# A change to a kernel

A Trainium2 kernel in raw Bass. Each change is traced through the code before it is run; then its result is given, and at the end why.

## The inputs

The reference program's inputs, by name, type and shape:

~~~text
L0_attn_target: float32 [1, 2048, 128]
L0_attn_w_qkv: float32 [128, 384]
L0_attn_w_proj: float32 [128, 128]
L0_attn_b_proj: float32 [128]
L0_attn_ln_gamma: float32 [128]
L0_attn_ln_beta: float32 [128]
L0_ffn_cn_w1: float32 [128, 128]
L0_ffn_cn_b1: float32 [128]
L0_ffn_cn_w2: float32 [128, 64]
L0_ffn_cn_b2: float32 [64]
L0_ffn_cn_w3: float32 [64, 32]
L0_ffn_cn_b3: float32 [32]
L0_ffn_cn_w4: float32 [32, 1]
L0_ffn_cn_b4: float32 [1]
L0_ffn_gc_w1: float32 [128, 64]
L0_ffn_gc_b1: float32 [64]
L0_ffn_gc_w2: float32 [64, 32]
L0_ffn_gc_b2: float32 [32]
L0_ffn_gc_w3: float32 [32, 1]
L0_ffn_gc_b3: float32 [1]
L0_ffn_adaptive_range: float32 [1]
L1_attn_w_qkv: float32 [128, 384]
L1_attn_b_qkv: float32 [384]
L1_attn_a_q: float32 [8, 16]
L1_attn_b_q: float32 [16, 8]
L1_attn_a_v: float32 [8, 16]
L1_attn_b_v: float32 [16, 8]
L1_attn_w_proj: float32 [128, 128]
L1_attn_b_proj: float32 [128]
L1_ffn_router: float32 [128, 8]
L1_ffn_experts_gate: float32 [8, 128, 64]
L1_ffn_experts_up: float32 [8, 128, 64]
L1_ffn_experts_down: float32 [8, 64, 128]
L1_ffn_shared_gate: float32 [128, 128]
L1_ffn_shared_up: float32 [128, 128]
L1_ffn_shared_down: float32 [128, 128]
~~~

## The kernel

This version passes the check below. Parts that the changes do not touch are left out, as marked.

~~~python
import itertools
import math
import numpy as np
import concourse.bass as bass
from concourse import mybir
# ... lines 6 to 11 stand in the diff
P = 128
N = 2048
CW = 512
NC = N // CW
TW = 128
NT = N // TW
TPC = CW // TW
# ... lines 19 to 22 left out
HEADS = 16
HD = P // HEADS
# ... lines 25 to 29 left out
HALF = 64
MAXROW = 32
LOWEST = -3.0e38
# ... lines 33 to 39 stand in the diff
ED = 64
GROUPS = EXPERTS // 2 + 1
def chunk(t, c):
    return t[:, c * CW:(c + 1) * CW]
def tile(t, i):
    return t[:, i * TW:(i + 1) * TW]
class Names:
    def __init__(self, nc, stack, prefix):
        self.nc, self.stack, self.prefix = nc, stack, prefix
    def sem(self, name):
        return self.stack.enter_context(self.nc.semaphore(f"{self.prefix}_{name}"))
    def sb(self, name, shape, dt):
        return self.stack.enter_context(self.nc.sbuf_tensor(f"{self.prefix}_{name}", shape, dt))
    def dram(self, name, shape, dt):
        return self.nc.dram_tensor(f"{self.prefix}_{name}", shape, dt, kind="Internal").ap()
class Constants:
    EARLY = ("cn_w1", "cn_w2", "cn_w3", "cn_w4", "gc_w1", "gc_w2", "gc_w3", "cn_b1", "cn_b2", "cn_b3", "cn_b4",
             "gc_b1", "gc_b2", "gc_b3", "arange")
    LORA = ("aqT", "bq", "avT", "bv", "wqT1", "wvT1", "bq1", "bv1", "wproj1", "bproj1")
    LATE = ("wqkv0", "wproj0", "bproj0", "gamma", "beta", "wqkv1", "bk1", "router", "s_gate", "s_up", "s_down")
# ... lines 60 to 68 stand in the diff
        k["row_of"] = n.sb("row_of", [32, TPC, TW], fp32)
# ... lines 70 to 73 left out
        k["id32"] = n.sb("id32", [P, 32], bf16)
# ... lines 75 to 81 stand in the diff
        k["spread"] = n.sb("spread", [HALF, SUB, HEADS, HD], fp32)
        k["maxparts"] = n.sb("maxparts", [P, TPC, P], bf16)
# ... lines 84 to 95 stand in the diff
        for c in range(NC):
            sp.dma_start(chunk(k["x"], c), chunk(dram["x"], c)).then_inc(self.x_in[c], 16)
        for name in self.EARLY:
            sp.dma_start(k[name][:, :], dram[name]).then_inc(self.early_in, 16)
        for name in self.LORA:
            whole = k[name][:, :, :] if len(dram[name].shape) == 3 else k[name][:, :]
# ... lines 102 to 110 stand in the diff
        for half, whole in (("ident_h", "identb"), ("hide_q", "mask_q")):
            for j in range(2):
# ... lines 113 to 119 stand in the diff
        for b, sign in enumerate((1.0, -1.0, -1.0, 1.0)):
# ... lines 121 to 130 left out
        nc.vector.memset(k["v_op"][:, :, :, HD:HD + 1], 1.0).then_inc(self.filled, 1)
# ... lines 132 to 188 left out
    def __init__(self, nc, n, ps, k):
        self.nc, self.ps, self.k = nc, ps, k
        self.std = k["std"]
        self.centre_ready, self.centred, self.squared = n.sem("centre_ready"), n.sem("centred"), n.sem("squared")
        self.var_ready, self.std_ready, self.inverted = n.sem("var_ready"), n.sem("std_ready"), n.sem("inverted")
        self.spread, self.out = n.sem("spread"), n.sem("out")
    def pe_centre(self, pe, i, c, src, bank):
        pe.matmul(self.ps[:, bank, :], self.k["centre_of"][:, :], chunk(src, c), start=True, stop=True)\
            .then_inc(self.centre_ready, 1)
    def pe_var(self, pe, i, c, bank, apart=False):
        pe.wait_ge(self.squared, NC * i + c + 1)
        if not apart:
            pe.wait_ge(self.centred, NC * i + c + 1)
        for u in range(TPC):
            mm = pe.matmul(self.ps[0:32, bank, 0:TW], self.k["var_of"][:, u, :], tile(self.k["sq"], TPC * c + u),
                           start=(u == 0), stop=(u == TPC - 1))
        mm.then_inc(self.var_ready, 1)
    def pe_spread(self, pe, i, c, bank):
        pe.wait_ge(self.inverted, NC * i + c + 1)
        for u in range(TPC):
            mm = pe.matmul(tile(self.ps[:, bank, :], u), self.k["row_of"][:, u, :], self.std[:, c, :],
                           start=True, stop=True, skip_group_check=True)
        mm.then_inc(self.spread, 1)
    def dve_centre(self, dve, i, c, bank, squared_here=False):
        dve.wait_ge(self.centre_ready, NC * i + c + 1)
        if not squared_here:
            dve.wait_ge(self.squared, NC * i + c + 1)
        self.nc.vector.tensor_copy(chunk(self.k["cen"], c), self.ps[:, bank, :])\
            .then_inc(self.centred, 1)
# ... lines 218 to 220 left out
        self.nc.vector.tensor_tensor(chunk(self.k["sq"], c), cen, cen, ALU.mult).then_inc(self.squared, 1)
    def dve_invert(self, dve, i, c):
        dve.wait_ge(self.std_ready, NC * i + c + 1)
        self.nc.vector.reciprocal(self.std[:, c, :], self.std[:, c, :]).then_inc(self.inverted, 1)
    def dve_norm(self, dve, i, c, dst, bank):
        dve.wait_ge(self.spread, NC * i + c + 1)
        self.nc.vector.tensor_tensor(chunk(dst, c), chunk(self.k["cen"], c), self.ps[:, bank, :], ALU.mult)\
            .then_inc(self.out, 1)
# ... lines 229 to 236 left out
    def act_square(self, act, i, c, bank):
        act.wait_ge(self.centre_ready, NC * i + c + 1)
        self.nc.scalar.activation(chunk(self.k["sq"], c), self.ps[:, bank, :], ACT.Square).then_inc(self.squared, 1)
    def act_root(self, act, i, c, bank):
        act.wait_ge(self.var_ready, NC * i + c + 1)
        self.nc.scalar.activation(self.std[:, c, :], self.ps[0:32, bank, 0:TW], ACT.Sqrt, bias=self.k["eps"][0:32, 0:1])\
            .then_inc(self.std_ready, 1)
class Coupled:
    SUMS, GLOBAL, LORA = 7, 7, 6
    def __init__(self, nc, n, ps, k, norm, ln, x_done, earlier):
        first = earlier is None
        self.nc, self.ps, self.k, self.norm, self.ln, self.x_done, self.first = nc, ps, k, norm, ln, x_done, first
        self.xn, self.x = k["xn"], k["x"]
        self.h1, self.h2, self.h3 = k["h1"], k["h2"], k["h3"]
        self.th, self.base, self.step, self.turned = k["th"], k["base"], k["step"], k["turned"]
# ... lines 252 to 270 left out
        self.use = 0 if earlier is None else 1
# ... lines 272 to 282 left out
        ps, k, xn = self.ps, self.k, self.xn
# ... lines 284 to 359 left out
    def sp(self, sp):
# ... lines 361 to 369 left out
    def act(self, act):
        nc, ps, k = self.nc, self.ps, self.k
# ... lines 372 to 389 left out
        if self.first:
            act.wait_ge(k["constants"].early_in, Constants.EARLY_IN)
# ... lines 392 to 397 stand in the diff
            if s > self.start:
# ... lines 399 to 449 left out
        nc, ps, k = self.nc, self.ps, self.k
# ... lines 451 to 453 left out
            nc.vector.scalar_tensor_tensor(out=k["bd"][name][:, :], in0=ps[:, self.LORA, P * b:P * b + P],
                                           scalar=LORA_SCALE, in1=k["ident"][:, :], op0=ALU.mult, op1=ALU.add)\
                .then_inc(self.bd_ready, 1)
    def dve_weights(self, dve):
        nc, ps, k = self.nc, self.ps, self.k
# ... lines 459 to 467 left out
    def dve(self, dve):
        nc, ps, k = self.nc, self.ps, self.k
# ... lines 470 to 476 left out
        nc.vector.tensor_scalar(u[:, 1:2], u[:, 1:2], u[:, 2:3], BASE_COUPLING, ALU.mult, ALU.add).then_inc(self.scal, 1)
# ... lines 478 to 481 left out
        for s in range(self.start, self.end):
# ... lines 483 to 497 left out
                self.dve_constant(dve, s, c)
# ... lines 499 to 552 stand in the diff
                mm = pe.transpose(turn[0:3 * EXPERTS, TW * t:TW * t + TW],
                                  k["parts"][:, 2 * TPC * r + t, :, :].rearrange("p a e -> p (a e)"), k["identb"][:, :])
            mm.then_inc(self.turned, 1)
        def coefficients(i):
            c, g = steps[i]
            if c % 2 == 0 and g == 0:
                pe.wait_ge(self.coef_ready, c // 2 + 1)
            pe.wait_ge(self.hid_ready, i)
            pe.matmul(ps[:, self.BC, :], k["pick"][:, g, :, :].rearrange("p a e -> p (a e)"),
# ... lines 562 to 650 stand in the diff
        def link(ins):
            self.links += 1
            ins.then_inc(self.chain, 1)
# ... lines 654 to 660 stand in the diff
                                    ALU.subtract).then_inc(self.lg_ready, 1)
        def probabilities(r):
            tiles = slice(2 * TPC * r, 2 * TPC * r + 2 * TPC)
            dve.wait_ge(self.exped, r + 1)
            link(nc.vector.tensor_reduce(rsum[:, tiles, 0], pr[:, tiles, :], AX.X, ALU.add))
            link(nc.vector.reciprocal(rsum[:, tiles, :], rsum[:, tiles, :]))
            link(nc.vector.tensor_tensor(pr[:, tiles, :], pr[:, tiles, :],
                                         rsum[:, tiles, :].to_broadcast([P, 2 * TPC, EXPERTS]), ALU.mult))
        def best(r, rank_no):
# ... lines 670 to 680 left out
        def split(r):
# ... lines 682 to 687 left out
            nc.vector.tensor_copy(parts[:, tiles, 1, :], sc[:, tiles, :]).then_inc(self.parted, 1)
# ... lines 689 to 700 stand in the diff
            dve.wait_ge(self.silued, i + 1)
            if i >= 2:
                dve.wait_ge(self.down_done, i - 1)
# ... lines 704 to 752 stand in the diff
                best(1, 0)
            elif i == 7:
# ... lines 755 to 774 stand in the diff
# ... lines 775 to 783 left out
        self.steps = list(self.step_no)
# ... lines 785 to 804 left out
    def with_ends(self, order):
        last = max(i for i, o in enumerate(order) if o[0] == "fill")
# ... lines 807 to 809 left out
        out, steps, done = order[:last + 1], 0, 0
# ... lines 811 to 848 left out
        maxed, turned, begun = {}, {}, set()
# ... lines 850 to 886 left out
class Attention:
    ST, SUM, MX = 3, 3, 4
    def __init__(self, nc, n, ps, k, causal, lora, weights, wproj, bproj, into, out_done, done, norm, ln, end_bank, earlier):
        self.nc, self.ps, self.k, self.causal, self.lora = nc, ps, k, causal, lora
        self.plan = Plan(causal)
        self.NP = 12 if causal else 8
        self.weights, self.wproj, self.bproj, self.into, self.out_done = weights, wproj, bproj, into, out_done
        self.done, self.norm, self.ln, self.end_bank = done, norm, ln, end_bank
        self.xn, self.num = k["xn"], k["cen"]
# ... lines 896 to 940 left out
        for bank, w in ((k_bank, 1), (q_bank, 0)):
# ... lines 942 to 959 left out
        for i, bank, w in ((2 * c, k_bank, 1), (2 * c + 1, q_bank, 0)):
# ... lines 961 to 981 left out
        for i, bank, w in ((2 * c, k_bank, 1), (2 * c + 1, q_bank, 0)):
# ... lines 983 to 1046 left out
        bank, half = self.end_bank + c, piece % 2
# ... lines 1048 to 1073 left out
        bank = self.end_bank + c
# ... lines 1075 to 1082 left out
        ps, k, plan, causal, ST, SUM, MX, NP = self.ps, self.k, self.plan, self.causal, self.ST, self.SUM, self.MX, self.NP
# ... lines 1084 to 1199 left out
    def pe_shares(self, pe, c, bank):
        pe.wait_ge(self.inverted, c + 1)
        if self.causal and c == 0:
            pe.wait_ge(self.k["constants"].cleared, Constants.ALL_CLEARED)
        w = CW // SUB
        for t in range(SUB):
            mm = pe.matmul(self.ps[:, bank, w * t:w * t + w], self.k["spread"][:, t, :, :].rearrange("p h d -> p (h d)"),
                           self.k["den"][:, c, :], start=True, stop=True, skip_group_check=True)
        mm.then_inc(self.spread, 1)
    def pe_project(self, pe, c, bank):
        pe.wait_ge(self.normed, c + 1)
        pe.matmul(self.ps[:, bank, :], self.wproj, chunk(self.num, c), start=True, stop=True).then_inc(self.projected, 1)
    def dve_invert(self, dve, c):
        dve.wait_ge(self.shares_in[c], self.shares_loaded)
        self.nc.vector.reciprocal(self.k["den"][:, c, :], self.k["den"][:, c, :]).then_inc(self.inverted, 1)
# ... lines 1215 to 1222 left out
        nc, ps, k, plan, ST, SUM, NP = self.nc, self.ps, self.k, self.plan, self.ST, self.SUM, self.NP
        prob, q_max, sums = k["prob"], k["q_max"], k["sums"]
# ... lines 1225 to 1259 left out
        nc, ps, k, plan, MX = self.nc, self.ps, self.k, self.plan, self.MX
# ... lines 1261 to 1295 left out
        hi, mid, lo = (rows[:, :, :, MAXROW + p] for p in range(3))
# ... lines 1297 to 1308 left out
        filled, turned, done = -1, -1, 0
# ... lines 1310 to 1324 left out
    def sp(self, sp):
        k, plan, causal = self.k, self.plan, self.causal
        q_all, k_all, part, sums, den = (k[name] for name in ("q_all", "k_all", "part", "sums", "den"))
# ... lines 1328 to 1363 left out
        def load_sums(c):
            cols = slice(CW * c, CW * c + CW)
            for a in range(2):
                sp.wait_ge(self.sums_sent[a], 16 * 4 * (PAIRS // 2) * (c + 1))
            sp.dma_start(den[:, c, :], self.sums_dram[:, HD, cols].rearrange("h (s t) -> h s t", s=SUB))\
                .then_inc(self.shares_in[c], 16)
            sp.dma_start(chunk(self.num, c), self.sums_dram[:, 0:HD, cols]).then_inc(self.shares_in[c], 16)
        if causal:
            sp.wait_ge(k["constants"].cleared, Constants.ROWS_CLEARED)
        for i in range(2 * NC):
            send_parts(i)
            if causal and i == 1:
                sp.wait_ge(self.parts_sent[0], 16 * 2)
                load_group(0)
        if causal:
            sp.wait_ge(self.parts_sent[1], 16 * 2)
            load_group(1)
        else:
            sp.wait_ge(self.parts_sent[0], 16 * 2 * NC)
            for g in (1, 2, 3):
                load_group(g)
        for m in range(plan.count):
            send_sums(m)
            if causal and m in (PAIRS, 2 * PAIRS):
# ... lines 1388 to 1393 stand in the diff
            if m % PAIRS == PAIRS - 1:
                load_sums(m // PAIRS)
def macaron(nc, dram, out):
    with ExitStack() as stack:
        n = Names(nc, stack, "m")
        ps = stack.enter_context(nc.psum_tensor("ps", [P, 8, CW], fp32))
# ... lines 1400 to 1405 stand in the diff
        k["prob"] = prob[:, :].rearrange("p (b n) -> p b n", b=12)
        k["th"], k["base"], k["step"] = (prob[:, N * b:N * b + N] for b in range(3))
        words = part[:, :].bitcast(fp32)
# ... lines 1409 to 1419 stand in the diff
        k["coefT"] = prob[0:3 * EXPERTS, 6 * CW:8 * CW].bitcast(bf16)
# ... lines 1421 to 1426 left out
        x_done, att_done, stored = n.sem("x_done"), n.sem("att_done"), n.sem("stored")
        k["std"] = n.sb("std", [32, NC, TW], fp32)
        norm, norm_m = Norm(nc, Names(nc, stack, "n"), ps, k), Norm(nc, Names(nc, stack, "nm"), ps, k)
        LN_M = 0
        LN_A, LN_B, LN_C, LN_D, LN_E, LN_F = range(6)
        ffn_a = Coupled(nc, Names(nc, stack, "af"), ps, k, norm, LN_A, x_done, None)
        wqkv0, wqkv1 = k["wqkv0"], k["wqkv1"]
        att_b = Attention(nc, Names(nc, stack, "ba"), ps, k, True, False,
# ... lines 1435 to 1446 stand in the diff
                constants.sp(sp)
                ffn_a.sp(sp)
                constants.sp_halves(sp)
                att_b.sp(sp)
# ... lines 1451 to 1457 stand in the diff
            def _(pool):
                constants.pool(pool)
# ... lines 1460 to 1468 stand in the diff
                    for _ in range(count):
                        pe.matmul(ps[:, 2, :], k["identb"][:, :], k["maxparts"][:, :, :].rearrange("p q r -> p (q r)"),
                                  start=True, stop=True)
                pe.wait_ge(constants.filled, 3)
                pe.wait_ge(constants.made, Constants.CENTRE_MADE)
                for c in range(NC):
                    pe.wait_ge(constants.x_in[c], 16)
# ... lines 1476 to 1478 left out
                pe.wait_ge(constants.made, Constants.ROWS_MADE)
# ... lines 1480 to 1540 left out
                norm.pe_spread(pe, LN_D, 0, NC)
# ... lines 1542 to 1567 stand in the diff
                for c in range(NC):
# ... lines 1569 to 1580 left out
                def ffn_end(ffn, ln, bank):
# ... lines 1582 to 1632 left out
                ffn_c.dve_total(dve, 2)
# ... lines 1634 to 1651 stand in the diff
                norm.dve_norm(dve, LN_F, 0, xn, 5)
# ... lines 1653 to 1660 stand in the diff
                    col = (ACT.Sqrt, ACT.Gelu, ACT.Exp).index(function)
                    nc.scalar.activation(k["warm"][:, col:col + 1], k["eps"][:, :], function)
                act.wait_ge(constants.filled, 3)
# ... lines 1664 to 1670 left out
                def ffn_end(ln, bank, then):
# ... lines 1672 to 1674 left out
                    norm.act_root(act, ln, 0, NC - bank)
# ... lines 1676 to 1682 stand in the diff
                    att_b.act_middle(act, c)
# ... lines 1684 to 1701 left out
                for t in range(8 + NC - 1):
                    for c in range(NC):
                        if 0 <= t - c < 8:
# ... lines 1705 to 1720 stand in the diff
                att_e.act_build(act, 0)
                att_e.act_build(act, 1)
                att_e.act_loop(act)
# ... lines 1724 to 1731 stand in the diff
    z = {"x": f["L0_attn_target"][0].T}
# ... lines 1733 to 1765 left out
    dram = {name: nc.dram_tensor(f"in_{name}", a.shape, mybir.dt.from_np(a.dtype), kind="ExternalInput").ap()
            for name, a in arrays.items()}
# ... lines 1768 to 1771 left out
~~~

## The check

Each version is built for the chip and then run in the instruction-level simulator with its race detector on. The run must end, and the outputs must be finite and agree with the reference within bounds. A version can fail by a data race, a semaphore race, a deadlock, NaN or inf, wrong values, a read of memory that it has not written, or a refusal by the build. The simulator fills memory that was never written with NaN and refuses most reads of bytes that still belong to an earlier tile.

## Change 1, to the kernel above

~~~diff
--- before.py
+++ after.py
@@ -6,6 +6,7 @@
 from contextlib import ExitStack
 fp32 = mybir.dt.float32
 bf16 = mybir.dt.bfloat16
+fp32r = mybir.dt.float32r
 ALU = mybir.AluOpType
 ACT = mybir.ActivationFunctionType
 AX = mybir.AxisListType
@@ -33,7 +34,7 @@
 Q_ROWS = {0: (0, 8, 16), 1: (24, 40), 2: (48,)}
 K_ROWS = {0: (0, 24, 48), 1: (8, 40), 2: (16,)}
 SUB = HALF // HEADS
-VC, VW = 32, 16
+VC, VW = 32, HD + 1
 HALF_CW = CW // 2
 TWO_ONES = float(np.array([0x3F803F80], np.uint32).view(np.float32)[0])
 EXPERTS = 8
@@ -60,9 +61,12 @@
     def __init__(self, nc, n, dram, k):
         self.nc, self.dram, self.k = nc, dram, k
         for name in self.EARLY + self.LORA + self.LATE:
-            k[name] = n.sb(name, list(dram[name].shape), fp32)
-        k["e_gate"] = n.sb("e_gate", [P, EXPERTS, ED], fp32)
-        k["e_up"] = n.sb("e_up", [P, EXPERTS, ED], fp32)
+            if name not in ("aqT", "avT"):
+                k[name] = n.sb(name, list(dram[name].shape), fp32)
+        for b, name in enumerate(("aqT", "avT")):
+            k[name] = k["sums"][:, b, :].rearrange("p (u r) -> p u r", u=2)
+        k["e_parts"] = n.sb("e_parts", [P, 2, 2, EXPERTS * ED], fp32r)
+        k["x_parts"] = n.sb("x_parts", [P, 2, 2, CW], fp32r)
         k["e_down"] = n.sb("e_down", [P, EXPERTS // 2, P], fp32)
         k["centre_of"] = n.sb("centre_of", [P, P], fp32)
         k["var_of"] = n.sb("var_of", [P, TPC, 32], fp32)
@@ -75,7 +79,7 @@
         k["select"] = n.sb("select", [P, 2, 3, 2, P], bf16)
         k["max_ones"] = n.sb("max_ones", [P, 1], fp32)
         k["mask_q"] = n.sb("mask_q", [P, 2 * TW], bf16)
-        k["hidden"] = n.sb("hidden", [P, 2, 2, 2 * TW], bf16)
+        k["hidden"] = k["sq"][:, 0:CW].bitcast(bf16).rearrange("p (u j w) -> p u j w", u=2, j=2)
         k["ident_h"] = n.sb("ident_h", [P, 2, TW], bf16)
         k["hide_q"] = n.sb("hide_q", [P, 2, TW], bf16)
         k["pick"] = n.sb("pick", [3 * EXPERTS, EXPERTS // 2, 2, ED], bf16)
@@ -84,12 +88,13 @@
         k["q_all"] = n.sb("q_all", [P, PAIRS, N], bf16)
         k["k_all"] = n.sb("k_all", [P, PAIRS, N], bf16)
         k["v_op"] = n.sb("v_op", [P, NT, HEADS, VW], fp32)
-        k["bd"] = {name: n.sb("bd" + name, [P, P], fp32) for name in "qv"}
+        k["bd"] = {name: tile(k["sq"], b) for b, name in enumerate("qv")}
         k["wl"] = {name: n.sb("wl" + name, [P, P], fp32) for name in "qv"}
         k["bias_q"], k["bias_v"], k["bias_o"] = (n.sb(name, [P, 1], fp32) for name in ("bias_q", "bias_v", "bias_o"))
         self.x_in = [n.sem(f"x_in{c}") for c in range(NC)]
         self.early_in, self.lora_in, self.late_in = n.sem("early_in"), n.sem("lora_in"), n.sem("late_in")
         self.filled, self.made, self.cleared = n.sem("filled"), n.sem("made"), n.sem("cleared")
+        self.e_split = n.sem("e_split")
     CENTRE_MADE, ROWS_MADE, IDENT_MADE, CLEARED = 2, 2, 3, 6
     def sp(self, sp):
         k, dram = self.k, self.dram
@@ -102,9 +107,20 @@
             sp.dma_start(whole, dram[name]).then_inc(self.lora_in, 16)
         for name in self.LATE:
             sp.dma_start(k[name][:, :], dram[name]).then_inc(self.late_in, 16)
-        for name in ("e_gate", "e_up"):
-            sp.dma_start(k[name][:, :, :], dram[name].rearrange("e h d -> h e d")).then_inc(self.late_in, 16)
         sp.dma_start(k["e_down"][:, :, :], dram["e_down"].rearrange("(g e) d h -> (e d) g h", e=2)).then_inc(self.late_in, 16)
+    def sp_experts(self, sp):
+        for w, name in enumerate(("e_gate", "e_up")):
+            sp.dma_start(self.k["e_raw"][:, w, :].rearrange("p (e d) -> p e d", e=EXPERTS),
+                         self.dram[name].rearrange("e h d -> h e d")).then_inc(self.early_in, 16)
+    def pool_experts(self, pool):
+        k = self.k
+        pool.wait_ge(self.early_in, self.EARLY_IN + 32)
+        for w in range(2):
+            hi, lo = (k["e_parts"][:, w, t, :] for t in range(2))
+            pool.tensor_copy(hi, k["e_raw"][:, w, :]).then_inc(self.e_split, 1)
+            pool.wait_ge(self.e_split, 2 * w + 1)
+            pool.tensor_tensor(lo, k["e_raw"][:, w, :], hi, ALU.subtract).then_inc(self.e_split, 1)
+    E_SPLIT = 4
     def sp_halves(self, sp):
         k = self.k
         sp.wait_ge(self.made, self.IDENT_MADE)
@@ -113,7 +129,7 @@
                 for h in range(2):
                     sp.dma_start(k[half][HALF * j:HALF * j + HALF, h, :], k[whole][HALF * h:HALF * h + HALF, -TW:])\
                         .then_inc(self.late_in, 16)
-    EARLY_IN, LORA_IN, LATE_IN = 16 * len(EARLY), 16 * len(LORA), 16 * (len(LATE) + 3 + 8)
+    EARLY_IN, LORA_IN, LATE_IN = 16 * len(EARLY), 16 * len(LORA), 16 * (len(LATE) + 1 + 8)
     def dve(self, dve):
         nc, k = self.nc, self.k
         nc.vector.memset(k["eps"][:, :], EPS)
@@ -392,6 +408,8 @@
         nc.scalar.activation(self.hb4[:, :], k["cn_b4"][:, :], ACT.Copy, scale=0.5).then_inc(self.halves, 1)
         nc.scalar.activation(self.ghb3[:, :], k["gc_b3"][:, :], ACT.Copy, scale=0.5).then_inc(self.halves, 1)
         act.wait_ge(self.halves, 2 * self.use + 2)
+        if not self.first:
+            act.wait_ge(k["constants"].e_split, Constants.E_SPLIT)
         for s in range(self.start, self.end):
             h1(s, 0)
             h1(s, 1)
@@ -499,54 +517,78 @@
             self.dve_update(dve, s, 0)
             self.dve_update(dve, s, 1)
 class Experts:
-    def __init__(self, nc, n, ps, k, norm, ln, next_ln):
-        self.nc, self.ps, self.k, self.norm, self.ln, self.next_ln = nc, ps, k, norm, ln, next_ln
+    def __init__(self, nc, n, ps, k, norm, ln, next_ln, before, earlier):
+        self.nc, self.ps, self.k, self.norm, self.ln, self.next_ln, self.before = nc, ps, k, norm, ln, next_ln, before
         self.xn, self.x = k["xn"], k["x"]
         self.routed, self.lg_ready, self.chain, self.exped = n.sem("routed"), n.sem("lg_ready"), n.sem("chain"), n.sem("exped")
         self.parted, self.turned, self.coef_ready = n.sem("parted"), n.sem("turned"), n.sem("coef_ready")
         self.gate_done, self.up_done, self.silued = n.sem("gate_done"), n.sem("up_done"), n.sem("silued")
         self.gated, self.bc_done, self.hid_ready = n.sem("gated"), n.sem("bc_done"), n.sem("hid_ready")
         self.down_done, self.added = n.sem("down_done"), n.sem("added")
-        self.steps = [(c, GROUPS - 1) for c in range(NC)] + [(c, g) for c in range(NC) for g in range(GROUPS - 1)]
+        self.x_split = n.sem("x_split") if earlier is None else earlier.x_split
+        self.x_base = 0 if earlier is None else 2 * NC
+        shared = [(c, GROUPS - 1) for c in range(NC)]
+        routed = [(c, g) for c in range(NC) for g in range(GROUPS - 1)]
+        first = NC if before is None else NC - 1
+        self.steps = shared[:first] + routed[:GROUPS - 1] + shared[first:] + routed[GROUPS - 1:]
+        self.begin = first
+        self.routed_no = {i: r for r, i in enumerate(i for i, (c, g) in enumerate(self.steps) if g < GROUPS - 1)}
+        self.ends = [i for i, (c, g) in enumerate(self.steps) if g >= GROUPS - 2]
         self.links = 0
-    BC, TURN, DOWN = 4, 5, 6
+    BC, TURN, DOWN, SPARE = 4, 5, 6, 7
     def unit(self, i):
-        c, g = self.steps[i]
-        return c if g == GROUPS - 1 else NC + c
-    def pe(self, pe, spread_late, before=None):
-        ps, k, xn, steps = self.ps, self.k, self.xn, self.steps
+        return sum(1 for e in self.ends if e < i)
+    def finished(self, c):
+        return self.unit(self.steps.index((c, GROUPS - 2))) + 1
+    def pe(self, pe):
+        ps, k, xn, steps, before, norm = self.ps, self.k, self.xn, self.steps, self.before, self.norm
         turn = ps[:, self.TURN, :].bitcast(bf16)
+        last = NC - 1
         def router(r):
-            pe.wait_ge(self.norm.out, NC * self.ln + 2 * r + 2)
+            pe.wait_ge(norm.out, NC * self.ln + 2 * r + 2)
+            bank = self.TURN if r == 0 else self.SPARE
             for t in range(2 * TPC * r, 2 * TPC * r + 2 * TPC):
-                mm = pe.matmul(ps[:, self.TURN - r, EXPERTS * t:EXPERTS * t + EXPERTS], tile(xn, t), k["router"][:, :],
+                mm = pe.matmul(ps[:, bank, EXPERTS * t:EXPERTS * t + EXPERTS], tile(xn, t), k["router"][:, :],
                                start=True, stop=True, skip_group_check=True)
             mm.then_inc(self.routed, 1)
         def gate_up(i):
             c, g = steps[i]
-            if i < NC:
-                pe.wait_ge(self.norm.out, NC * self.ln + c + 1)
+            shared = g == GROUPS - 1
+            if shared:
+                pe.wait_ge(norm.out, NC * self.ln + c + 1)
+                if before is None and i < 2:
+                    pe.wait_ge(norm.std_ready, NC * self.ln + i + 3)
+            elif g == 0:
+                pe.wait_ge(self.x_split, self.x_base + 2 * c + 2)
             if i >= 2:
                 pe.wait_ge(self.silued, i - 1)
-                pe.wait_ge(self.hid_ready, i - 1)
-            shared = g == GROUPS - 1
-            wg = k["s_gate"][:, :] if shared else k["e_gate"][:, 2 * g:2 * g + 2, :].rearrange("p e d -> p (e d)")
-            wu = k["s_up"][:, :] if shared else k["e_up"][:, 2 * g:2 * g + 2, :].rearrange("p e d -> p (e d)")
-            pe.matmul(ps[:, i % 2, :], wg, chunk(xn, c), start=True, stop=True).then_inc(self.gate_done, 1)
-            pe.matmul(ps[:, 2 + i % 2, :], wu, chunk(xn, c), start=True, stop=True).then_inc(self.up_done, 1)
+                if i - 2 in self.routed_no:
+                    pe.wait_ge(self.gated, self.routed_no[i - 2] + 1)
+                else:
+                    pe.wait_ge(self.hid_ready, i - 1)
+            if shared:
+                pe.matmul(ps[:, i % 2, :], k["s_gate"][:, :], chunk(xn, c), start=True, stop=True).then_inc(self.gate_done, 1)
+                pe.matmul(ps[:, 2 + i % 2, :], k["s_up"][:, :], chunk(xn, c), start=True, stop=True).then_inc(self.up_done, 1)
+                return
+            x_hi, x_lo = (k["x_parts"][:, c % 2, t, :] for t in range(2))
+            for w, bank, done in ((0, i % 2, self.gate_done), (1, 2 + i % 2, self.up_done)):
+                w_hi, w_lo = (k["e_parts"][:, w, t, P * g:P * g + P] for t in range(2))
+                pe.matmul(ps[:, bank, :], w_hi, x_hi, start=True, stop=False)
+                pe.matmul(ps[:, bank, :], w_hi, x_lo, start=False, stop=False)
+                pe.matmul(ps[:, bank, :], w_lo, x_hi, start=False, stop=True).then_inc(done, 1)
         def down(i):
             c, g = steps[i]
             m = self.unit(i)
             shared = g == GROUPS - 1
-            if (shared or g == 0) and m >= 2:
-                pe.wait_ge(self.added, m - 1)
+            if (shared or g == 0) and m >= 1:
+                pe.wait_ge(self.added, m)
             pe.wait_ge(self.hid_ready, i + 1)
             wd = k["s_down"][:, :] if shared else k["e_down"][:, g, :]
-            pe.matmul(ps[:, self.DOWN + m % 2, :], wd, k["hid"][:, i % 2, :], start=(shared or g == 0),
+            pe.matmul(ps[:, self.DOWN, :], wd, k["hid"][:, i % 2, :], start=(shared or g == 0),
                       stop=(shared or g == GROUPS - 2)).then_inc(self.down_done, 1)
         def transposes(r):
             pe.wait_ge(self.parted, 3 * r + 3)
-            pe.wait_ge(self.lg_ready, 2)
+            pe.wait_ge(self.lg_ready, 1)
             if r > 0:
                 pe.wait_ge(self.coef_ready, r)
             for t in range(2 * TPC):
@@ -562,89 +604,114 @@
                       chunk(k["coefT"], c), start=True, stop=True).then_inc(self.bc_done, 1)
         pe.wait_ge(k["constants"].late_in, Constants.LATE_IN)
         pe.wait_ge(k["constants"].cleared, Constants.ALL_CLEARED)
+        pe.wait_ge(k["constants"].e_split, Constants.E_SPLIT)
+        gate_up(0)
         router(0)
-        if spread_late:
-            for c in (2, 3):
-                self.norm.pe_spread(pe, self.ln, c, NC + c)
-        if before is not None:
-            before.pe_shares(pe, NC - 1, self.BC)
-        gate_up(0)
-        if before is not None:
-            before.pe_project(pe, NC - 1, self.BC)
-        gate_up(1)
         if before is None:
-            router(1)
+            norm.pe_spread(pe, self.ln, 2, NC + 2)
+            gate_up(1)
+            norm.pe_spread(pe, self.ln, 3, NC + 3)
         else:
-            pe.wait_ge(before.out_done, before.done + NC)
-            self.norm.pe_centre(pe, self.ln, NC - 1, self.x, self.BC)
-        norm, ln, x = self.norm, self.next_ln, self.x
+            before.pe_shares(pe, last, self.BC)
+            norm.pe_spread(pe, self.ln, 2, self.SPARE)
+            gate_up(1)
+            before.pe_project(pe, last, self.BC)
+        ln, x = self.next_ln, self.x
         for i in range(len(steps)):
             if i >= 1:
                 down(i - 1)
-            if i == 1 and before is not None:
-                norm.pe_spread(pe, self.ln, NC - 1, self.BC)
             if i + 2 < len(steps):
                 gate_up(i + 2)
-            if i == 0 and before is not None:
-                norm.pe_var(pe, self.ln, NC - 1, self.BC)
-            if i == 1 and before is not None:
-                router(1)
-            if i == 3:
-                transposes(0)
+            if before is None:
+                if i == 0:
+                    router(1)
+                elif i == 2:
+                    transposes(0)
+            else:
+                if i == 0:
+                    pe.wait_ge(before.out_done, before.done + NC)
+                    norm.pe_centre(pe, self.ln, last, x, self.SPARE)
+                elif i == 1:
+                    norm.pe_var(pe, self.ln, last, self.SPARE)
+                    transposes(0)
+                elif i == 2:
+                    norm.pe_spread(pe, self.ln, last, self.SPARE)
+                elif i == 3:
+                    router(1)
             if i == 9:
                 transposes(1)
-            if i + 1 >= NC and i + 1 < len(steps):
+            if i + 1 in self.routed_no:
                 coefficients(i + 1)
             if ln is not None:
                 if i == 10:
-                    pe.wait_ge(self.added, NC + 1)
+                    pe.wait_ge(self.added, self.finished(0))
+                    pe.wait_ge(self.lg_ready, 2)
+                    norm.pe_centre(pe, ln, 0, x, self.SPARE)
+                elif i == 12:
+                    norm.pe_var(pe, ln, 0, self.SPARE)
+                elif i == 14:
+                    norm.pe_spread(pe, ln, 0, self.SPARE)
+                    pe.wait_ge(self.added, self.finished(1))
                     pe.wait_ge(self.coef_ready, 2)
-                    norm.pe_centre(pe, ln, 0, x, self.TURN)
-                elif i == 12:
-                    norm.pe_var(pe, ln, 0, self.TURN)
-                elif i == 14:
-                    norm.pe_spread(pe, ln, 0, self.TURN)
-                elif i == 16:
-                    pe.wait_ge(norm.out, NC * ln + 1)
                     norm.pe_centre(pe, ln, 1, x, self.TURN)
                 elif i == 18:
                     norm.pe_var(pe, ln, 1, self.TURN)
-                    pe.wait_ge(self.added, NC + 3)
-                    norm.pe_centre(pe, ln, 2, x, self.DOWN)
+                    pe.wait_ge(norm.out, NC * ln + 1)
+                    pe.wait_ge(self.added, self.finished(2))
+                    norm.pe_centre(pe, ln, 2, x, self.SPARE)
         down(len(steps) - 1)
-    def act(self, act, before=None):
-        nc, ps, k = self.nc, self.ps, self.k
+    def pool(self, pool):
+        k = self.k
+        for c in range(NC):
+            pool.wait_ge(self.norm.out, NC * self.ln + c + 1)
+            if c >= 2:
+                pool.wait_ge(self.up_done, self.steps.index((c - 2, GROUPS - 2)) + 1)
+            hi, lo = (k["x_parts"][:, c % 2, t, :] for t in range(2))
+            pool.tensor_copy(hi, chunk(self.xn, c)).then_inc(self.x_split, 1)
+            pool.wait_ge(self.x_split, self.x_base + 2 * c + 1)
+            pool.tensor_tensor(lo, chunk(self.xn, c), hi, ALU.subtract).then_inc(self.x_split, 1)
+    def act(self, act):
+        nc, ps, k, before = self.nc, self.ps, self.k, self.before
         turn = ps[:, self.TURN, :].bitcast(bf16)
         def exponentials(r):
             tiles = slice(2 * TPC * r, 2 * TPC * r + 2 * TPC)
             act.wait_ge(self.lg_ready, r + 1)
             nc.scalar.activation(k["pr"][:, tiles, :], k["lg"][:, tiles, :], ACT.Exp).then_inc(self.exped, 1)
-        exponentials(0)
+        def coefficients(r):
+            act.wait_ge(self.turned, r + 1)
+            nc.scalar.activation(k["coefT"][:, 2 * CW * r:2 * CW * r + 2 * CW], turn[0:3 * EXPERTS, :], ACT.Copy)\
+                .then_inc(self.coef_ready, 1)
         for i in range(len(self.steps)):
-            if i == 5:
-                exponentials(1)
-            if i == 2 and before is not None:
-                self.norm.act_square(act, self.ln, NC - 1, self.BC)
-            if i == 3 and before is not None:
-                self.norm.act_root(act, self.ln, NC - 1, self.BC)
-            if i == 4 or i == 11:
-                r = 0 if i == 4 else 1
-                act.wait_ge(self.turned, r + 1)
-                nc.scalar.activation(k["coefT"][:, 2 * CW * r:2 * CW * r + 2 * CW], turn[0:3 * EXPERTS, :], ACT.Copy)\
-                    .then_inc(self.coef_ready, 1)
+            if i == 1:
+                exponentials(0)
+            if before is None:
+                if i == 3:
+                    exponentials(1)
+                elif i == 5:
+                    coefficients(0)
+            else:
+                if i == 3:
+                    self.norm.act_square(act, self.ln, NC - 1, self.SPARE)
+                elif i == 4:
+                    self.norm.act_root(act, self.ln, NC - 1, self.SPARE)
+                    coefficients(0)
+                elif i == 6:
+                    exponentials(1)
+            if i == 11:
+                coefficients(1)
             act.wait_ge(self.gate_done, i + 1)
             if i >= 2:
                 act.wait_ge(self.hid_ready, i - 1)
             nc.scalar.activation(k["act_g"][:, i % 2, :], ps[:, i % 2, :], ACT.Silu).then_inc(self.silued, 1)
             if self.next_ln is not None:
                 if i == 13:
-                    self.norm.act_square(act, self.next_ln, 0, self.TURN)
+                    self.norm.act_square(act, self.next_ln, 0, self.SPARE)
                 elif i == 14:
-                    self.norm.act_root(act, self.next_ln, 0, self.TURN)
-                elif i == 19:
+                    self.norm.act_root(act, self.next_ln, 0, self.SPARE)
+                elif i == 17:
                     self.norm.act_square(act, self.next_ln, 1, self.TURN)
-    def dve(self, dve, before=None):
-        nc, ps, k, steps = self.nc, self.ps, self.k, self.steps
+    def dve(self, dve):
+        nc, ps, k, steps, before = self.nc, self.ps, self.k, self.steps, self.before
         last = NC - 1
         lg, pr, pa, sc, rank, coef, parts = (k[name] for name in ("lg", "pr", "pa", "sc", "rank", "coef", "parts"))
         one, top, rsum = k["one"], k["top"], k["rsum"]
@@ -654,7 +721,8 @@
             dve.wait_ge(self.chain, self.links)
         def logits(r):
             tiles = slice(2 * TPC * r, 2 * TPC * r + 2 * TPC)
-            scores = ps[:, self.TURN - r, 2 * TPC * EXPERTS * r:2 * TPC * EXPERTS * (r + 1)].rearrange("p (t e) -> p t e", e=EXPERTS)
+            bank = self.TURN if r == 0 else self.SPARE
+            scores = ps[:, bank, 2 * TPC * EXPERTS * r:2 * TPC * EXPERTS * (r + 1)].rearrange("p (t e) -> p t e", e=EXPERTS)
             dve.wait_ge(self.routed, r + 1)
             link(nc.vector.tensor_reduce(top[:, tiles, 0], scores, AX.X, ALU.max))
             nc.vector.tensor_tensor(lg[:, tiles, :], scores, top[:, tiles, :].to_broadcast([P, 2 * TPC, EXPERTS]),
@@ -689,12 +757,12 @@
             dve.wait_ge(self.parted, 3 * r + 2)
             nc.vector.tensor_tensor(parts[:, tiles, 2, :], sc[:, tiles, :], parts[:, tiles, 1, :], ALU.subtract)\
                 .then_inc(self.parted, 1)
-        def add(m, downs):
-            c = m % NC
-            dve.wait_ge(self.down_done, downs)
-            if m >= NC:
+        def add(i):
+            c, m = steps[i][0], self.unit(i)
+            dve.wait_ge(self.down_done, i + 1)
+            if m >= 1:
                 dve.wait_ge(self.added, m)
-            nc.vector.scalar_tensor_tensor(out=chunk(self.x, c), in0=ps[:, self.DOWN + m % 2, :], scalar=0.5,
+            nc.vector.scalar_tensor_tensor(out=chunk(self.x, c), in0=ps[:, self.DOWN, :], scalar=0.5,
                                            in1=chunk(self.x, c), op0=ALU.mult, op1=ALU.add).then_inc(self.added, 1)
         def shared(i):
             dve.wait_ge(self.up_done, i + 1)
@@ -704,49 +772,59 @@
             nc.vector.tensor_tensor(k["hid"][:, i % 2, :], k["act_g"][:, i % 2, :], ps[:, 2 + i % 2, :], ALU.mult)\
                 .then_inc(self.hid_ready, 1)
         def routed(i):
+            r = self.routed_no[i]
             dve.wait_ge(self.up_done, i + 1)
             dve.wait_ge(self.silued, i + 1)
             nc.vector.tensor_tensor(k["hid_a"][:, i % 2, :], k["act_g"][:, i % 2, :], ps[:, 2 + i % 2, :], ALU.mult)\
                 .then_inc(self.gated, 1)
-            dve.wait_ge(self.bc_done, i - NC + 1)
-            dve.wait_ge(self.gated, i - NC + 1)
+            dve.wait_ge(self.bc_done, r + 1)
+            dve.wait_ge(self.gated, r + 1)
             dve.wait_ge(self.down_done, i - 1)
             nc.vector.tensor_tensor(k["hid"][:, i % 2, :], k["hid_a"][:, i % 2, :], ps[:, self.BC, :], ALU.mult)\
                 .then_inc(self.hid_ready, 1)
+        norm, ln = self.norm, self.next_ln
         for e in range(EXPERTS):
             nc.vector.memset(rank[:, :, e], float(EXPERTS - e))
+        shared(0)
         logits(0)
-        if before is not None:
+        if before is None:
+            norm.dve_norm(dve, self.ln, 2, self.xn, NC + 2)
+            probabilities(0)
+            best(0, 0)
+            shared(1)
+            norm.dve_norm(dve, self.ln, 3, self.xn, NC + 3)
+            best(0, 1)
+            split(0)
+            logits(1)
+            add(0)
+            shared(2)
+            add(1)
+            shared(3)
+            add(2)
+        else:
             before.dve_divide(dve, last, self.BC)
-        probabilities(0)
-        shared(0)
-        if before is not None:
+            probabilities(0)
+            norm.dve_norm(dve, self.ln, 2, self.xn, self.SPARE)
+            best(0, 0)
             before.dve_add(dve, last, self.BC)
-        best(0, 0)
-        if before is not None:
-            self.norm.dve_centre(dve, self.ln, last, self.BC)
-        shared(1)
-        best(0, 1)
-        if before is not None:
-            self.norm.dve_invert(dve, self.ln, last)
-        else:
-            logits(1)
-        add(0, 1)
-        if before is not None:
-            self.norm.dve_norm(dve, self.ln, last, self.xn, self.BC)
-        shared(2)
-        if before is not None:
-            logits(1)
-        split(0)
-        add(1, 2)
-        shared(3)
-        add(2, 3)
-        norm, ln = self.norm, self.next_ln
-        for i in range(NC, len(steps)):
-            c, g = steps[i]
-            routed(i)
-            if i == 4:
-                add(3, 4)
+            shared(1)
+            best(0, 1)
+            split(0)
+            shared(2)
+            norm.dve_centre(dve, self.ln, last, self.SPARE)
+            add(0)
+            norm.dve_invert(dve, self.ln, last)
+            add(1)
+            norm.dve_norm(dve, self.ln, last, self.xn, self.SPARE)
+        for i in range(self.begin, len(steps)):
+            if i in self.routed_no:
+                routed(i)
+            else:
+                shared(i)
+            if i - 1 in self.ends:
+                add(i - 1)
+            if i == 4 and before is not None:
+                logits(1)
             elif i == 5:
                 probabilities(1)
             elif i == 6:
@@ -755,20 +833,17 @@
                 best(1, 1)
             elif i == 8:
                 split(1)
-            if g == 0 and c >= 1:
-                add(NC + c - 1, i)
             if ln is not None:
                 if i == 11:
-                    norm.dve_centre(dve, ln, 0, self.TURN)
+                    norm.dve_centre(dve, ln, 0, self.SPARE)
                 elif i == 14:
                     norm.dve_invert(dve, ln, 0)
                 elif i == 16:
-                    norm.dve_norm(dve, ln, 0, self.xn, self.TURN)
-                elif i == 17:
+                    norm.dve_norm(dve, ln, 0, self.xn, self.SPARE)
                     norm.dve_centre(dve, ln, 1, self.TURN)
                 elif i == 19:
-                    norm.dve_centre(dve, ln, 2, self.DOWN)
-        add(2 * NC - 1, len(steps))
+                    norm.dve_centre(dve, ln, 2, self.SPARE)
+        add(len(steps) - 1)
 class Plan:
     AHEAD = 6
     def __init__(self, causal):
@@ -1388,6 +1463,8 @@
                 c = m // PAIRS + 1
                 sp.wait_ge(self.parts_sent[c], 16 * 2)
                 load_group(c)
+                if c == NC - 1:
+                    k["constants"].sp_experts(sp)
             if not causal and m < 2:
                 load_group(2 * m + 4)
                 load_group(2 * m + 5)
@@ -1400,6 +1477,7 @@
         k = {"x": n.sb("x", [P, N], fp32), "xn": n.sb("xn", [P, N], fp32)}
         x, xn = k["x"], k["xn"]
         k["cen"], k["sq"], k["warm"] = n.sb("cen", [P, N], fp32), n.sb("sq", [P, N], fp32), n.sb("warm", [P, 3], fp32)
+        k["sums"] = n.sb("pv", [P, 2, HALF_CW], fp32)
         constants = k["constants"] = Constants(nc, n, dram, k)
         part, prob = n.sb("part", [P, 6 * N], bf16), n.sb("prob", [P, 12 * CW], fp32)
         k["part"] = part[:, :].rearrange("p (w t n) -> p w t n", w=2, t=3)
@@ -1409,11 +1487,11 @@
         k["h1"], k["h2"] = words[:, 0:N], words[:, N:N + 2 * CW].rearrange("p (g n) -> p g n", g=2)
         k["h3"] = words[:, N + 2 * CW:N + 3 * CW]
         k["turned"] = words[:, N + 3 * CW:2 * N + 3 * CW]
+        k["e_raw"] = words[:, 0:2 * CW].rearrange("p (w n) -> p w n", w=2)
         k["q_max"] = [n.sb(f"q_max{a}", [P, CW], bf16) for a in range(2)]
         k["blockmax"] = n.sb("blockmax", [P, Plan.AHEAD, TPC, 2, NC], fp32)
         k["negmax"] = n.sb("negmax", [P, Plan.AHEAD, TPC, 2], fp32)
         k["maxrest"] = n.sb("maxrest", [P, TPC, 2], fp32)
-        k["sums"] = n.sb("pv", [P, 2, HALF_CW], fp32)
         k["den"] = n.sb("den", [HALF, NC, CW // SUB], fp32)
         for b, name in enumerate(("act_g", "hid_a", "hid")):
             k[name] = prob[:, 2 * CW * b:2 * CW * b + 2 * CW].rearrange("p (g n) -> p g n", g=2)
@@ -1435,12 +1513,12 @@
                           [wqkv0[:, 0:P], wqkv0[:, P:2 * P], wqkv0[:, 2 * P:3 * P]],
                           k["wproj0"][:, :], k["bproj0"][:, 0:1], xn, att_done, 0, norm_m, LN_M, 4, None)
         ffn_c = Coupled(nc, Names(nc, stack, "cf"), ps, k, norm, LN_C, x_done, ffn_a)
-        moe_d = Experts(nc, Names(nc, stack, "df"), ps, k, norm, LN_D, LN_E)
+        moe_d = Experts(nc, Names(nc, stack, "df"), ps, k, norm, LN_D, LN_E, None, None)
         att_e = Attention(nc, Names(nc, stack, "ea"), ps, k, False, True,
                           [k["wl"]["q"][:, :], wqkv1[:, P:2 * P], k["wl"]["v"][:, :]],
                           k["wproj1"][:, :], k["bias_o"][:, 0:1], x, x_done, E_DONE, norm, LN_F, 5, att_b)
         att_b.stage_norm, att_b.stage_ln, att_e.stage_norm, att_e.stage_ln = norm, LN_B, norm, LN_E
-        moe_f = Experts(nc, Names(nc, stack, "ff"), ps, k, norm, LN_F, None)
+        moe_f = Experts(nc, Names(nc, stack, "ff"), ps, k, norm, LN_F, None, att_e, moe_d)
         with nc.Block() as block:
             @block.sync
             def _(sp):
@@ -1451,7 +1529,7 @@
                 ffn_c.sp(sp)
                 att_e.sp(sp)
                 for c in range(NC):
-                    sp.wait_ge(moe_f.added, NC + c + 1)
+                    sp.wait_ge(moe_f.added, moe_f.finished(c))
                     sp.dma_start(chunk(out, c), chunk(x, c)).then_inc(stored, 16)
                 sp.wait_ge(stored, 16 * NC)
             @block.gpsimd
@@ -1460,9 +1538,12 @@
                 for c in range(NC):
                     att_b.pool_low(pool, c)
                 att_b.pool_loop(pool)
+                constants.pool_experts(pool)
+                moe_d.pool(pool)
                 for c in range(NC):
                     att_e.pool_low(pool, c)
                 att_e.pool_loop(pool)
+                moe_f.pool(pool)
             @block.tensor
             def _(pe):
                 def keep_clock(count):
@@ -1542,26 +1623,26 @@
                 norm.pe_var(pe, LN_D, 2, 2, True)
                 norm.pe_spread(pe, LN_D, 1, NC + 1)
                 norm.pe_var(pe, LN_D, 3, 3, True)
-                moe_d.pe(pe, True)
+                moe_d.pe(pe)
                 att_e.pe_queries_keys(pe, 0)
                 pe.wait_ge(moe_d.added, 2 * NC)
-                norm.pe_centre(pe, LN_E, 3, x, 7)
-                norm.pe_var(pe, LN_E, 2, 6)
+                norm.pe_centre(pe, LN_E, 3, x, Experts.DOWN)
+                norm.pe_var(pe, LN_E, 2, Experts.SPARE)
                 norm.pe_spread(pe, LN_E, 1, Experts.TURN)
                 att_e.pe_values(pe, 0)
-                norm.pe_var(pe, LN_E, 3, 7)
-                norm.pe_spread(pe, LN_E, 2, 6)
+                norm.pe_var(pe, LN_E, 3, Experts.DOWN)
+                norm.pe_spread(pe, LN_E, 2, Experts.SPARE)
                 pe.wait_ge(norm.out, NC * LN_E + 2)
                 att_e.pe_queries_keys(pe, 1)
-                norm.pe_spread(pe, LN_E, 3, 7)
+                norm.pe_spread(pe, LN_E, 3, Experts.DOWN)
                 att_e.pe_build(pe, 0)
                 att_e.pe_build(pe, 1)
                 att_e.pe_loop(pe)
                 for c in (0, 1, 2):
                     norm.pe_var(pe, LN_F, c, 5 + c)
-                for c in (0, 1, 2):
+                for c in (0, 1):
                     norm.pe_spread(pe, LN_F, c, 5 + c)
-                moe_f.pe(pe, False, att_e)
+                moe_f.pe(pe)
             @block.vector
             def _(dve):
                 constants.dve(dve)
@@ -1634,18 +1715,16 @@
                 ffn_c.dve_total(dve, 3)
                 ffn_c.dve(dve)
                 ffn_end(ffn_c, LN_D, NC)
-                norm.dve_norm(dve, LN_D, 2, xn, NC + 2)
-                norm.dve_norm(dve, LN_D, 3, xn, NC + 3)
                 moe_d.dve(dve)
                 norm.dve_invert(dve, LN_E, 1)
                 att_e.dve_rest(dve, 0)
-                norm.dve_centre(dve, LN_E, 3, 7)
+                norm.dve_centre(dve, LN_E, 3, Experts.DOWN)
                 norm.dve_norm(dve, LN_E, 1, xn, Experts.TURN)
                 norm.dve_invert(dve, LN_E, 2)
                 norm.dve_invert(dve, LN_E, 3)
-                norm.dve_norm(dve, LN_E, 2, xn, 6)
+                norm.dve_norm(dve, LN_E, 2, xn, Experts.SPARE)
                 att_e.dve_rest(dve, 1)
-                norm.dve_norm(dve, LN_E, 3, xn, 7)
+                norm.dve_norm(dve, LN_E, 3, xn, Experts.DOWN)
                 att_e.dve_loop(dve)
                 norm.dve_invert(dve, LN_F, 0)
                 norm.dve_invert(dve, LN_F, 1)
@@ -1653,8 +1732,7 @@
                 norm.dve_invert(dve, LN_F, 2)
                 norm.dve_norm(dve, LN_F, 1, xn, 6)
                 att_e.dve_invert(dve, 3)
-                norm.dve_norm(dve, LN_F, 2, xn, 7)
-                moe_f.dve(dve, att_e)
+                moe_f.dve(dve)
             @block.scalar
             def _(act):
                 def warm(function):
@@ -1676,7 +1754,8 @@
                     norm.act_square(act, ln, 3, bank + 3)
                     for c in range(1, NC):
                         norm.act_root(act, ln, c, NC - bank + c)
-                    warm(then)
+                    if then is not None:
+                        warm(then)
                 ffn_end(LN_B, 0, ACT.Exp)
                 for c in (0, 1):
                     att_b.act_high(act, c)
@@ -1705,16 +1784,16 @@
                             b_end(t - c, c)
                 warm(ACT.Gelu)
                 ffn_c.act(act)
-                ffn_end(LN_D, NC, ACT.Exp)
+                ffn_end(LN_D, NC, None)
                 moe_d.act(act)
                 warm(ACT.Sqrt)
                 norm.act_root(act, LN_E, 1, Experts.TURN)
-                norm.act_square(act, LN_E, 2, 6)
+                norm.act_square(act, LN_E, 2, Experts.SPARE)
                 att_e.act_high(act, 0)
-                norm.act_square(act, LN_E, 3, 7)
+                norm.act_square(act, LN_E, 3, Experts.DOWN)
                 att_e.act_middle(act, 0)
-                norm.act_root(act, LN_E, 2, 6)
-                norm.act_root(act, LN_E, 3, 7)
+                norm.act_root(act, LN_E, 2, Experts.SPARE)
+                norm.act_root(act, LN_E, 3, Experts.DOWN)
                 att_e.act_values(act, 0)
                 att_e.act_high(act, 1)
                 att_e.act_middle(act, 1)
@@ -1724,8 +1803,7 @@
                 warm(ACT.Sqrt)
                 for c in (0, 1, 2):
                     norm.act_root(act, LN_F, c, 5 + c)
-                warm(ACT.Exp)
-                moe_f.act(act, att_e)
+                moe_f.act(act)
 def layout(inputs):
     f = {name: np.asarray(a) for name, a in inputs.items()}
     col = lambda name, times=1: np.tile(f[name].reshape(-1, 1), (times, 1))
~~~

### Trace

1. Hunks in order.
 - `fp32r` is added and `VW` goes 16 to 9.
 - `aqT`/`avT` become views of `sums`, `hidden` and `bd` become views of `sq`; `e_parts` and `x_parts` are new; `e_gate`/`e_up` go.
 - `sp_experts`, `pool_experts` and `e_split` are added; `LATE_IN` loses two loads.
 - `Coupled.act` waits on `e_split`.
 - `Experts` gets a new step order, one DOWN bank (6), SPARE 7, split matmuls and a Pool body.
 - The callers in `macaron` follow: stores, LN_E banks, LN_D/LN_F norms.

2. Space, bytes per partition. New: `e_parts` 2*2*512*4 = 8192, `x_parts` 8192, total 16384. Removed: `e_gate` and `e_up` 4096, `aqT`/`avT` 2048 (taken as 256 fp32 each), `hidden` 2048, `bd` 1024, `v_op` 16*16*7*4 = 7168, total 16384. The net is zero, so no overflow is added.

3. Does `e_raw` overwrite live `part` data? It is `words[:, 0:1024]`, the first 2048 bf16 columns. At m = 2*PAIRS, c = 3, `sp.wait_ge(self.parts_sent[c], 16 * 2)` precedes `sp_experts`; groups 0, 1 and 2 were waited for earlier on the same queue. All sends have landed, so those bytes are free on the printed lines.

4. `h1` occupies the same words in `ffn_c`. ACT waits `e_split >= 4` before `h1(s, 0)`, and Pool's fourth increment follows its last read of `e_raw`. Within Pool, `hi` is read back only after `wait_ge(self.e_split, 2 * w + 1)`, the wait the Trainium skill's GPSIMD reference asks for between Pool instructions. `early_in` gains 32 only after attention began; the EARLY_IN wait on ACT is long past.

5. `e_parts` and `x_parts` operands: Pool writes fp32r into SBUF, and PE takes fp32r on both sides with 128 weight columns and 512 moving columns into one fp32 bank. Three products, hi*hi, hi*lo and lo*hi, accumulate with start, middle, stop. Only lo*lo is dropped, a small term if the copy rounds to fp32r. Operand sizes are legal.

6. `x_parts` slots: Pool at c = 2 reuses slot 0 after `up_done >= steps.index((0, 3)) + 1`. The last up matmul ends that step and matmuls complete in order, so earlier gate reads are done. `x_base` 8 for `moe_f` continues the shared `x_split`; `moe_d` leaves exactly 2*4 = 8.

7. `moe_d` opening. `gate_up(0)` writes banks 0 and 2, where LN_D variances sat; `std_ready >= NC*ln + 3` covers roots 0..2. `gate_up(1)` writes 1 and 3 after the fourth root. `router(0)` uses bank 5 after `norm.out` 2. Spreads 2 and 3 use 6 and 7. `down(0)` writes bank 6 after `gate_up(2)` waited `norm.out` 3, and `router(1)` writes bank 7 after 4.

8. `moe_d` first trips for deadlock. DVE: `shared(0)`, `logits(0)`, norm 2, `probabilities(0)`; ACT gives `exped` at i=1 after `silued` 1. PE `down(1)` waits `added` 1, from `add(0)`, needing only `down(0)`. `transposes(0)` at i=2 needs `split(0)`, which precedes `logits(1)`. `coefficients(4)` at i=3 needs `coef_ready` 1 from ACT at i=5, whose `turned` 1 is already issued. `routed(4)` then has bc 1; `add(3)` follows and `down(4)` waits `added` 4. No cycle.

9. Single DOWN bank: every new unit waits `added >= m`, so the DVE read ends before its overwrite. `unit(7)` = 4, so `finished(0)` = 5; `finished(1)` = 6 and `finished(2)` = 7.

10. Does LN_E inside `moe_d` cross-wait? DVE at i=11 waits for a square that ACT issues at i=13. ACT needs `gate_done` 14 and `hid_ready` 12; `routed(11)` already gave 12, and `gate_up(13)` at PE i=11 needs `gated` for step 11. Thus it proceeds. At i=16 DVE waits for ACT's square at i=17: `gate_up(17)` is at PE i=15 and needs step 15 gated; `hid_ready` 16 exists. The last centre, DVE i=19, needs the square ACT issues after its loop and after root 1; PE `pe_var(1)` at i=18 precedes it. Bank 7 is rewritten only after `norm.out` NC*ln+1.

11. `moe_f` order: shared 0..2, routed c0 at 3..6, shared c3 at 7, then c1 8..11, c2 12..15, c3 16..19. `gate_up(0)` now precedes `pe_shares`, so is a wait on attention's PSUM reads lost? It waits `norm.out` NC*LN_F+1, issued on DVE after `att_e.dve_loop` and dependent on an ACT root issued after `act_loop`; both queues are strict FIFO in the Trainium skill's PSUM page. That closes banks 0 to 3.

12. `moe_f` first trips. Spread 2 goes to 7, norm 2 reads it, and `gate_up(2)` waits `norm.out` 3 before `pe_centre(last)` into 7. `dve_add` precedes `shared(1)`, satisfying `out_done`. ACT squares at i=3, DVE centres after `shared(2)`, PE var at i=1 completes. `add(0)` needs `down(0)`, already issued; invert needs ACT root at i=4, whose `gate_up(3)` was issued. Spread 3 at i=2, norm 3, `router(1)` at i=3 all follow. `coefficients(3)` takes bank 4 after `out_done`.

13. `moe_f` middle and end. `shared(7)` gives `hid_ready` 8, `add(6)` waits `down(6)` at PE i=7, and `down(7)` at i=8 waits `added` 4. `split(1)` at DVE i=8 precedes PE's `transposes(1)` at i=9. `finished(0)` = 4, `finished(3)` = 8, so the stores wait correctly.

14. After `moe_d`: `added >= 8` precedes centre 3 into bank 6; bank 7 carries chunk 2 consistently on PE, ACT and DVE. The banks inside `pe_queries_keys` are left out.

15. Aliases. `aqT` and `avT` must be consumed before attention writes `sums`; `bd` must be read before LN_B squares; `hidden` must be written after LN_B and finished before `sq` chunk 0 is squared again. The deciding lines are left out. Likewise a reader of `v_op` columns past 8 is not visible; the printed memset covers column `HD`, still inside width 9.

16. Weighing: the printed semaphores, banks and space all close. The riskiest new access in print is `e_raw` over `part` and `h1`, closed by `parts_sent` and `act.wait_ge(k["constants"].e_split, Constants.E_SPLIT)`. The remaining doubt lies in the `sq` and `sums` aliases, as a possible race. The forecast is a pass.

Verdict before the run: it passes the check (chance of passing: 73 in 100).

### Result

The version passed the check. It also gave the right result on a Trainium2 chip.

## Why change 1 passed

A near version failed with a data race:

~~~text
PsumBankConflict: PSUM bank conflict (core 0): PE WRITE(ps) and the earlier Activation READ(ps) both use PSUM bank 2, partitions 0-31, and nothing orders them: the earlier instruction is Activation instruction #855 and engine PE is only synchronized with Activation instructions through #854.
Prior Instruction I-19138 : ACT Activation wait:S[n_var_ready]>=15 out=[dt.float32@m_std_set+256:[[512, 32], [1, 128]]] in=[dt.float32@ps_set+1024:[[4096, 32], [1, 128]], dt.float32@m_eps_set:[[1, 32], [1, 1]], 1, 0] func=ActivationFunctionType.Sqrt  update:S[n_std_ready]++1
[cut]
~~~

From that version to this one:

~~~diff
--- before.py
+++ after.py
@@ -557,4 +557,6 @@
             if shared:
                 pe.wait_ge(norm.out, NC * self.ln + c + 1)
+                if before is None and i < 2:
+                    pe.wait_ge(norm.std_ready, NC * self.ln + i + 3)
             elif g == 0:
                 pe.wait_ge(self.x_split, self.x_base + 2 * c + 2)
~~~

The easiest break was at the start of `moe_d`. In the old `Experts.pe`, `norm.pe_spread` for chunks 2 and 3 came before `gate_up(0)`. Its wait on `self.inverted` put PE behind both ACT roots. The change issues `gate_up(0)` first and moves those spreads later.

The near version lacks the lines `if before is None and i < 2:` and `pe.wait_ge(norm.std_ready, NC * self.ln + i + 3)`. Its message shows an ACT Sqrt, I-19138, waiting `S[n_var_ready]>=15`. That is 4*3+2+1, the root of chunk 2 for LN_D = 3, reading bank 2, partitions 0-31. The printed part of the message does not name the PE matmul. In the printed order only `gate_up(0)`'s up matmul, into `ps[:, 2 + i % 2, :]`, writes bank 2 between that chunk's variance and the spread that waits for its root. PE was synchronized only through #854, likely root 1, reached through spread 1.

The added wait is 12+0+3 = 15 for step 0, exactly what that Sqrt posts. For step 1 it is 16, covering root 3 in bank 3.

The deciding rule, one engine ordered behind another's read of the same bank and quadrant, comes from the message and the Trainium skill's PSUM page. That page also records a chip error for such overlaps. The near version on a chip: not run.

The trace in hindsight. The forecast was right. Step 7 decided it: it quotes `std_ready >= NC*ln + 3` and the fourth root before step 1's banks, which is the wait the near version lacked. Recounted: 15 and 16 with LN_D = 3. No step that bears on the verdict is false. Step 4 overstates its source: the page asks for that wait where a different Q7 core wrote the partitions being read, and here both Pool instructions cover the same partitions; the order it describes is in the code all the same. Step 16 named `e_raw` as the riskiest access; the near run points to step 7's banks instead. Step 11 rests on left-out attention reads and on queue order, and steps 14 and 15 on left-out lines. The pass settles in the simulator the `sq` and `sums` alias doubts and the `v_op` width, and the chip run adds a right result.

To carry over. When a matmul is moved ahead of other PE work, list the waits that work carried, and check that each bank the matmul writes is still ordered behind every other engine's last read of it.
